# A change to a kernel

A Trainium2 kernel in Tile. Each change is traced through the code before it is run; then its result is given, and at the end why.

## The inputs

From the reference program:

~~~python
kernel_name = 'mk_perceiver_d1_seqx_r2_0d6eca'
~~~

The reference program's inputs, by name, type and shape:

~~~text
x: float32 [1, 256, 512]
ctx_1024: float32 [1, 25088, 512]
L0_xattn_Wq: float32 [512, 512]
L0_xattn_bq: float32 [512]
L0_xattn_Wk: float32 [512, 512]
L0_xattn_bk: float32 [512]
L0_xattn_Wv: float32 [512, 512]
L0_xattn_bv: float32 [512]
L0_attn_w_in: float32 [1536, 512]
L0_attn_kernel_offsets: float32 [16, 16]
L0_attn_kernel_amplitudes: float32 [16, 16]
L0_attn_kernel_sharpness: float32 [16, 16]
L0_ffn_Wg: float32 [512, 8]
L0_ffn_W1: float32 [8, 512, 1024]
L0_ffn_W2: float32 [8, 512, 1024]
L0_ffn_W3: float32 [8, 1024, 512]
~~~

## The kernel

This version passes the check below. Parts that the changes do not touch are left out, as marked.

~~~python
from contextlib import ExitStack
import concourse.bass as bass
import concourse.tile as tile
from concourse import mybir
from concourse._compat import with_exitstack
F32 = mybir.dt.float32
F32R = mybir.dt.float32r
AF = mybir.ActivationFunctionType
ALU = mybir.AluOpType
AX = mybir.AxisListType
PSUM = bass.MemoryType.PSUM
DRAM = bass.MemoryType.DRAM
D = 512
NTOK = 256
NQ = 128
NH = 8
NK = 12544
CB = 512
E = 8
HID = 1024
CAP = 128
NT = E + 1
NM = 256
NREF = 1
SAFE = 2.0**60
NBLK = 29
AH = 16
HD = 32
XSCALE = 0.125
ASCALE = 1.0 / (HD ** 0.5)
EPS = 1e-5
def bias_ap(rep, h, p, p2, more):
    o, base = {0: (1, 127), 1: (0, 128), -1: (0, 127)}[p2 - p]
    row = rep[2 * h + o, 0, :]
    return bass.AP(
        tensor=row.tensor, offset=row.offset + base, ap=[[255, 128], *more, [1, 128]]
    )
def rank_top(nc, pool, lg, tri, mask):
    mine = lg.unsqueeze(2).broadcast_to([128, E, E])
    other = lg.unsqueeze(1).broadcast_to([128, E, E])
    gt = pool.tile([128, E, E], F32, name="ggt", bufs=2)
    nc.vector.tensor_tensor(gt, other, mine, ALU.is_gt)
    eq = pool.tile([128, E, E], F32, name="geq", bufs=2)
    nc.vector.tensor_tensor(eq, other, mine, ALU.is_equal)
    nc.vector.tensor_mul(eq, eq, tri)
    nc.vector.tensor_add(gt, gt, eq)
    rank = pool.tile([128, E], F32, name="grank", bufs=2)
    nc.vector.reduce_sum(rank, gt, axis=AX.X)
    nc.vector.tensor_scalar(mask, rank, 1.5, None, ALU.is_lt)
def combine(nc, pool, lg, mask, comb):
    nm = pool.tile([128, 1], F32, name="gnm", bufs=2)
    nc.vector.tensor_reduce(nm, lg, AX.X, ALU.max, negate=True)
    em = pool.tile([128, E], F32, name="gem", bufs=2)
    nc.scalar.activation(em, lg, AF.Exp, bias=nm)
    nc.vector.tensor_mul(em, em, mask)
    sm = pool.tile([128, 1], F32, name="gsm2", bufs=2)
    nc.vector.reduce_sum(sm, em, axis=AX.X)
    nc.vector.reciprocal(sm, sm)
    nc.vector.tensor_scalar(comb, em, sm, None, ALU.mult)
# ... lines 60 to 67 left out
):
    nc = tc.nc
    out_v = out.rearrange("(i p) c -> i p c", p=2)
    const = ctx.enter_context(tc.tile_pool(name="const", bufs=1))
    fast = ExitStack()
    small = fast.enter_context(tc.tile_pool(name="small", bufs=4))
    dram = ctx.enter_context(tc.tile_pool(name="dram", bufs=2, space=DRAM))
    psp = fast.enter_context(tc.tile_pool(name="psp", bufs=2, space=PSUM))
    aux = {"pool": None, "tag": "av"}
    rawp = fast.enter_context(tc.tile_pool(name="raw", bufs=8))
    blk = fast.enter_context(tc.tile_pool(name="blk", bufs=NBLK))
    def ps_tile(tag, shape=(128, 512)):
        if tag == "pt":
            tag = aux["tag"]
        pool = psp if tag in ("pj", "av") else aux["pool"]
        return pool.tile(list(shape), F32, tag=tag, name=f"ps_{tag}")
    def raw_tile():
        return rawp.tile([128, 512], F32, tag="raw", name="raw")
    def blk_tile(shape=(128, 2, 512), dt=F32R):
        return blk.tile(list(shape), dt, tag="blk", name="blk")
    def r32(ap):
        return ap.bitcast(F32)
    def split(hi, lo, src, eng_hi=None, eng_lo=None):
        (eng_hi or nc.scalar.copy)(hi, src)
        (eng_lo or nc.vector).tensor_sub(lo, src, r32(hi))
    def split_pair(src, eng_hi=None, eng_lo=None):
        t = blk_tile()
        split(t[:, 0, :], t[:, 1, :], src, eng_hi, eng_lo)
        return t[:, 0, :], t[:, 1, :]
    def mm3(ps, lhs, rhs, nk):
        for k in range(nk):
            mm3_step(ps, lhs(k), rhs(k), k == 0, k == nk - 1)
    def mm3_step(ps, lhs, rhs, start, stop):
        (lh, ll), (rh, rl) = lhs, rhs
        for i, (a, b) in enumerate(((lh, rh), (lh, rl), (ll, rh))):
            nc.tensor.matmul(ps, a, b, start=start and i == 0, stop=stop and i == 2)
    tri = const.tile([128, E, E], F32, name="tri")
    lt = const.tile([128, 128], F32, name="lt")
    iota = const.tile([128, CAP], F32, name="iota")
    wg_sb = const.tile([128, 4, E], F32, name="wg_sb")
    ones = const.tile([128, 128], F32, name="ones")
    nc.vector.memset(ones, 1.0)
    bad = const.tile([128, 2], F32, name="bad")
    flag = const.tile([128, 2], mybir.dt.int32, name="flag")
    mhalf = const.tile([128, 1], F32, name="mhalf")
    nc.vector.memset(mhalf, -0.5)
    def layernorm(dst, src):
        st = small.tile([128, nc.vector.BN_STATS_DIM], F32, name="ln_st")
        nc.vector.bn_stats(st, src)
        mv = small.tile([128, nc.vector.BN_AGGR_DIM], F32, name="ln_mv")
        nc.vector.bn_aggr(mv, st)
        ve = small.tile([128, 1], F32, name="ln_ve")
        nc.vector.tensor_scalar(ve, mv[:, 1:2], EPS, None, ALU.add)
        rs = small.tile([128, 1], F32, name="ln_rs")
        nc.gpsimd.tensor_tensor(rs, ve, mhalf, ALU.pow)
        nc.vector.tensor_scalar(dst, src, mv[:, 0:1], rs, ALU.subtract, ALU.mult)
    def turn4(src, tag="pt"):
        pt = ps_tile(tag, (128, 4, 128))
        for c in range(4):
            nc.tensor.transpose(pt[:, c, :], src[:, c * 128 : (c + 1) * 128], ident)
        return pt
    blocks = [(p, t0, min(CB, NK - t0)) for p in range(2) for t0 in range(0, NK, CB)]
    NB = len(blocks)
    xraw = {}
    cx = {}
    def load_chunk(b, c):
        p, t0, n = blocks[b]
        r = raw_tile()
        nc.sync.dma_start(out=r[:, :n], in_=ctxT[p, c * 128 : (c + 1) * 128, t0 : t0 + n])
        xraw[b, c] = r
    def load(b):
        for c in range(4):
            load_chunk(b, c)
    def csplit(b, c, *engs):
        n = blocks[b][2]
        r = xraw.pop((b, c))
        t = blk_tile()
        h, l = t[:, 0, :n], t[:, 1, :n]
        split(h, l, r[:, :n], *engs)
        cx[b, c] = (h, l)
    wraw = {}
    def load_w(nm, src, c):
        wraw[nm, c] = raw_tile()
        nc.sync.dma_start(out=wraw[nm, c], in_=src[c * 128 : (c + 1) * 128, :])
    warm = const.tile([128, 1], F32, name="warm")
# ... lines 153 to 156 left out
    bk_sb = const.tile([128, 4], F32, name="bk_sb")
    nc.sync.dma_start(out=bk_sb, in_=bk)
    x1 = const.tile([128, 2, D], F32, name="x1")
    nc.sync.dma_start(out=x1, in_=x.rearrange("(i p) c -> i p c", p=2))
    ident = const.tile([128, 128], F32, name="ident")
    nc.sync.dma_start(out=ident, in_=ident_d)
    bq_sb = const.tile([128, 4], F32, name="bq_sb")
    nc.sync.dma_start(out=bq_sb, in_=bq)
    ii = const.tile([128, 64], F32, name="ii")
    nc.sync.dma_start(out=ii, in_=ii_d)
    with ExitStack() as xs:
        aux["pool"] = xs.enter_context(tc.tile_pool(name="pss", bufs=1, space=PSUM))
        wp = xs.enter_context(tc.tile_pool(name="xw", bufs=1))
        pp = xs.enter_context(tc.tile_pool(name="pp", bufs=2))
        qd = wp.tile([128, 2, NH, 2, NQ], F32R, name="qd")
# ... lines 172 to 176 left out
        def row_half(g):
            return slice(64 * g, 64 * g + 64)
        def unit_k(b, j):
            n = blocks[b][2]
            s = slice(j * 128, j * 128 + 128)
            ps = ps_tile("pj")
            mm3(ps[:, :n], lambda k: (wk[k][0][:, s], wk[k][1][:, s]), lambda k: cx[b, k], 4)
            return lambda: k_done(ps, b, j)
        def k_done(ps, b, j):
            n = blocks[b][2]
            t = blk_tile()
            for g in range(2):
                r, o = row_half(g), row_half(1 - g)
                bias = bk_sb[r, j : j + 1]
                nc.scalar.activation(t[r, g, :n], ps[r, :n], AF.Identity, bias=bias)
                nc.vector.scalar_tensor_tensor(
                    t[o, g, :n], ps[r, :n], bias, r32(t[r, g, :n]), ALU.add, ALU.subtract
                )
            kt[b, j] = t
        def v_step(ps, b, i, k):
            s = slice(i * 128, i * 128 + 128)
            mm3_step(ps, (cx[b, k][0][:, s], cx[b, k][1][:, s]), wv[k], k == 0, k == 3)
        def v_done(ps, b, i):
            t = blk_tile((128, NH, 2, 64))
            psv = ps.rearrange("t (h d) -> t h d", h=NH)
            split(t[:, :, 0, :], t[:, :, 1, :], psv)
            vt[b, i] = t
        def unit_v(b, i):
            ps = ps_tile("pj")
            for k in range(4):
                v_step(ps, b, i, k)
            return lambda: v_done(ps, b, i)
        def units(b):
            nch = blocks[b][2] // 128
            return [lambda j=j: unit_k(b, j) for j in range(4)] + [
                lambda i=i: unit_v(b, i) for i in range(nch)
            ]
        vps = [ps_tile(t) for t in ("pj", "av", "pj", "av")]
# ... lines 215 to 225 left out
        xn = blk_tile(dt=F32)
        xh = blk_tile((128, 4, NTOK))
        xl = blk_tile((128, 4, NTOK))
# ... lines 229 to 242 left out
            ps = ps_tile("pj", (128, NTOK))
# ... lines 244 to 262 left out
        bias_dram = dram.tile([AH, 2, 256], F32, name="bias_dram", bufs=1)
        bias_rep = dram.tile([AH * 2, 128, 256], F32, name="bias_rep", bufs=1)
        def tisa():
            rel = raw_tile()
            nc.sync.dma_start(out=rel, in_=rel_d.partition_broadcast(128))
            sel = small.tile([128, 2, AH], F32, name="sel", bufs=1)
            nc.sync.dma_start(out=sel, in_=sel_d)
            prm = small.tile([128, 3, 2], F32, name="prm", bufs=1)
            for i, t in enumerate((toff, tamp, tsh)):
                nc.sync.dma_start(
                    out=prm[:, i, :], in_=t.rearrange("(t h) k -> (h k) t", t=2)
                )
            return rel, sel, prm
        def tisa_t(st, t):
            rel, sel, prm = st
            nsh = small.tile([128, 1], F32, name="nsh")
# ... lines 279 to 286 left out
            am = small.tile([128, AH], F32, name="am")
            nc.vector.tensor_scalar(am, sel[:, t, :], prm[:, 1, t : t + 1], None, ALU.mult)
            return am, diff
        def tisa_end(parts):
            psb = ps_tile("av", (AH, 512))
            for t in range(2):
                nc.tensor.matmul(psb, *parts[t], start=(t == 0), stop=(t == 1))
            bsb = raw_tile()[:AH, :]
            nc.vector.tensor_copy(bsb, psb)
            nc.gpsimd.dma_start(out=bias_dram.rearrange("h o m -> h (o m)"), in_=bsb)
            nc.gpsimd.dma_start(
                out=bias_rep,
# ... lines 299 to 305 left out
        def first(b):
            return blocks[b][1] == 0
        def key_max(b):
            p = blocks[b][0]
            mx = small.tile([128, NH], F32, name="mx", bufs=2)
            for j in range(4):
                ps = ps_tile("av", (128, 2, NM))
                k = kt[b, j]
                for g in range(2):
                    for i in range(2):
                        nc.tensor.matmul(
                            ps[:, g, :], qd[:, p, 2 * j + g, i, :], k[:, g, :NM],
                            start=(i == 0), stop=(i == 1),
                        )
                nc.vector.reduce_max(mx[:, 2 * j : 2 * j + 2], ps, axis=AX.X)
            md = dram.tile([NH, NQ], F32, name="md")
            nc.gpsimd.dma_start(out=md.rearrange("h q -> q h"), in_=mx)
            ref[p] = wp.tile([128, NH, NQ], F32, name="ref", bufs=NREF)
            nc.gpsimd.dma_start(out=ref[p], in_=md.partition_broadcast(128))
        def scores(b, j):
# ... lines 326 to 337 left out
            e = pp.tile([128, 4, 2 * NQ], F32, name="e")
# ... lines 339 to 344 left out
        def halves(b, j, e):
            p, t0, n = blocks[b]
            nch = n // 128
            t = pp.tile([128, 4, 2, 2, NQ], F32R, name="ptt")
            ev = e[:, :nch, :].rearrange("t i (h q) -> t i h q", h=2)
            split(t[:, :nch, :, 0, :], t[:, :nch, :, 1, :], ev)
            if first(b) and j == 0:
                lacc[p] = wp.tile([128, NH, NQ], F32, name="lacc")
            l = lacc[p][:, 2 * j : 2 * j + 2, :].rearrange("t h q -> t (h q)")
            u = e[:, 0:2, :]
            if nch == 4:
                u = pp.tile([128, 2, 2 * NQ], F32, name="lsum", bufs=1)
# ... lines 357 to 366 left out
            ps = ps_tile("av", (128, 2, 2 * NQ))
# ... lines 368 to 379 left out
        def add_up(b, j, ps):
            p = blocks[b][0]
            if first(b):
                if j == 0:
                    acc[p] = wp.tile([128, 4, 2, 2 * NQ], F32, name="acc")
                nc.scalar.copy(acc[p][:, j], ps)
            else:
                nc.vector.tensor_add(acc[p][:, j], acc[p][:, j], ps)
        def per_head(ap):
            return ap.unsqueeze(2).broadcast_to([128, NH, 64])
        def heads(ap):
            return ap.rearrange("q (h d) -> q h d", h=NH)
        fin = {}
        def finish_sum(p):
            pl = ps_tile("av", (128, NH))
            for h in range(NH):
                nc.tensor.matmul(
                    pl[:, h : h + 1], lacc[p][:, h, :], ones[:, 0:1], start=True, stop=True
                )
            rl = small.tile([128, NH], F32, name="rl")
            nc.vector.reciprocal(rl, pl)
            fin[p] = rl
            ok = small.tile([128, NH], F32, name="ok")
            nc.vector.tensor_scalar(ok, pl, SAFE, None, ALU.is_le)
            nc.vector.reduce_sum(bad[:, p : p + 1], ok, axis=AX.X)
        def finish(p):
            ps = ps_tile("av")
            for h in range(NH):
                for i in range(2):
                    nc.tensor.matmul(
                        ps[:, h * 64 : h * 64 + 64],
                        acc[p][:, h // 2, h % 2, i * NQ : i * NQ + NQ], ii,
                        start=(i == 0), stop=(i == 1),
                    )
            t = raw_tile()
            nc.vector.tensor_mul(heads(t), heads(ps), per_head(fin.pop(p)))
            nc.vector.tensor_add(x1[:, p, :], x1[:, p, :], t)
        wi = {}
        wi_raw = {}
        sa = {}
        def load_wi(i):
            g, c = divmod(i, 4)
            wi_raw[i] = raw_tile()
            e0 = (0, 2 * D, D)[g]
            nc.sync.dma_start(
                out=wi_raw[i], in_=winT[c * 128 : (c + 1) * 128, e0 : e0 + D]
            )
        def split_wi(i):
            wi[i] = split_pair(wi_raw.pop(i), *((nc.scalar.copy, nc.gpsimd) if i % 2 else ()))
        def pair(g, i):
            return g // 4 * 8 + g % 4 + 4 * i
        def load_bias(i):
            bt = blk_tile((128, 2, 2, 2, 128), F32)
            for p in range(2):
                for p2 in range(2):
                    src = bias_ap(bias_rep, pair(i, 0), p, p2, [[8 * 128 * 256, 2]])
                    nc.sync.dma_start(out=bt[:, :, p, p2, :], in_=src)
            sa["bt", i] = bt
        def sa_norm(p):
            if p == 0:
                sa["xn"] = blk_tile(dt=F32)
            layernorm(sa["xn"][:, p, :], x1[:, p, :])
        def sa_turn(p):
            pt = turn4(sa["xn"][:, p, :])
            t = blk_tile((128, 2, 4, 128))
            split(t[:, 0], t[:, 1], pt)
            sa["x", p] = t
        def sa_proj(p, g):
            t = sa["x", p]
            ps = ps_tile("pj")
            mm3(ps, lambda k: (t[:, 0, k, :], t[:, 1, k, :]), lambda k: wi[4 * g + k], 4)
            if g == 2:
                if p == 0:
                    sa["v"] = blk_tile(dt=F32)
                nc.scalar.copy(sa["v"][:, p, :], ps)
                return
            r = raw_tile()
            if g == 1:
                nc.scalar.mul(r, ps, ASCALE)
            else:
                nc.scalar.copy(r, ps)
            sa["kq", p, g] = r
        def sa_place(p, g):
            pt = turn4(sa.pop(("kq", p, g)))
            s = slice(p * 128, p * 128 + 128)
            h, l = ("kh", "kl") if g == 0 else ("qh", "ql")
            if p == 0:
                sa[h] = blk_tile((128, 4, NTOK))
                sa[l] = blk_tile((128, 4, NTOK))
            split(sa[h][:, :, s], sa[l][:, :, s], pt)
        extra = {}
        def at(b, h, f, *a):
            extra.setdefault((b, h), []).append((f, a))
        def tail_consts():
            nc.sync.dma_start(out=tri, in_=tri_d.partition_broadcast(128))
            nc.sync.dma_start(out=lt, in_=lt_d)
            nc.sync.dma_start(out=iota, in_=iota_d.partition_broadcast(128))
            nc.sync.dma_start(out=wg_sb, in_=wg.rearrange("(c p) e -> p c e", p=128))
# ... lines 478 to 487 left out
        at(NB - 2, 0, sa_norm, 0)
        at(NB - 2, 1, sa_turn, 0)
        for i in range(4):
            at(NB - 2, 0, load_wi, i)
            at(NB - 2, i, split_wi, i)
        for i in range(4, 12):
            at(NB - 2, i // 4, load_wi, i)
            if i < 8:
                at(NB - 1, (i - 4) // 2, split_wi, i)
        for i in range(8):
            at(NB - 1, i // 2, load_bias, i)
        at(NB - 1, 1, sa_proj, 0, 0)
        at(NB - 1, 2, sa_place, 0, 0)
        at(NB - 1, 2, sa_proj, 0, 1)
# ... lines 502 to 530 left out
        add = attend(*pend)
# ... lines 532 to 537 left out
        sa_place(0, 1)
        sa_proj(0, 2)
        sa_turn(1)
        sa_proj(1, 0)
        sa_proj(1, 1)
        sa_place(1, 0)
        sa_place(1, 1)
    with ExitStack() as es:
        aux["pool"] = es.enter_context(tc.tile_pool(name="pst", bufs=2, space=PSUM))
        aux["tag"] = "turn"
        mp = es.enter_context(tc.tile_pool(name="moe", bufs=1))
# ... lines 549 to 559 left out
        def wload(n):
            for t, m, c, g in seq[state["loaded"] : state["loaded"] + n]:
                src = {1: w1, 2: w2, 3: w3}[m]
                cs, gs = slice(c * 128, (c + 1) * 128), slice(g * 512, g * 512 + 512)
                if t < E:
                    src = src[t, cs, gs]
                else:
                    if "top" not in state:
                        state["top"] = nc.values_load(
                            flag[0:1, 1:2], engines=[mybir.EngineType.SP],
                            min_val=0, max_val=E - 1,
                        )
                    src = src[bass.ds(state["top"], 1), cs, gs].rearrange("e p d -> (e p) d")
                r = raw_tile()
                nc.sync.dma_start(out=r, in_=src)
                wrawq.append(r)
            state["loaded"] += n
        def wsplit(n):
            for key in seq[state["split"] : state["split"] + n]:
                i = state["split"]
                wts[key] = split_pair(
                    wrawq.pop(0),
                    nc.vector.tensor_copy if i % 3 == 0 else nc.scalar.copy,
                    nc.gpsimd if i % 2 == 0 else nc.vector,
                )
                state["split"] += 1
                wload(1)
        xf = mp.tile([128, 4, NTOK], F32, name="xf")
        lg = mp.tile([128, 2, E], F32, name="glg")
        mask = mp.tile([128, 2, E], F32, name="mask")
        slot = mp.tile([128, 2, E], F32, name="slot")
        comb = mp.tile([128, 2, E], F32, name="comb")
        sel = mp.tile([128, 2, NT, CAP], F32R, name="gsel")
        selT = mp.tile([128, NT, 2, 128], F32R, name="selT")
        comb2 = mp.tile([128, 2], F32, name="comb2")
        xs = {}
        def route_norm(p):
            if p == 0:
                xs["n"], xs["h"], xs["l"] = blk_tile(dt=F32), blk_tile(), blk_tile()
            layernorm(xs["n"][:, p, :], x1[:, p, :])
        def route_turn(p):
            pt = turn4(xs["n"][:, p, :])
            nc.scalar.copy(xf[:, :, p * 128 : p * 128 + 128], pt)
            split(
                xs["h"][:, p, :], xs["l"][:, p, :], xs["n"][:, p, :],
                nc.vector.tensor_copy, nc.gpsimd,
            )
        def route_rank(p):
            ps = ps_tile("pt", (128, E))
            for c in range(4):
                nc.tensor.matmul(
                    ps, xf[:, c, p * 128 : p * 128 + 128], wg_sb[:, c, :],
                    start=(c == 0), stop=(c == 3),
                )
            nc.vector.tensor_copy(lg[:, p, :], ps)
            rank_top(nc, small, lg[:, p, :], tri, mask[:, p, :])
        def route_slot(p):
            ps = ps_tile("pt", (128, E))
            nc.tensor.matmul(ps, lt, mask[:, p, :], start=True, stop=(p == 0))
            if p == 1:
                nc.tensor.matmul(ps, ones, mask[:, 0, :], start=False, stop=True)
            s = slot[:, p, :]
            nc.vector.scalar_tensor_tensor(s, ps, 1.0, mask[:, p, :], ALU.add, ALU.mult)
            nc.vector.tensor_scalar(s, s, -1.0, None, ALU.add)
        def route_sel(p, tiles):
            for t in tiles:
                nc.vector.tensor_scalar(
                    sel[:, p, t, :], iota, slot[:, p, t : t + 1], None, ALU.is_equal
                )
        def route_comb(p):
            combine(nc, small, lg[:, p, :], mask[:, p, :], comb[:, p, :])
        def route_top():
            ps = ps_tile("pt", (128, E))
            for p in range(2):
                nc.tensor.matmul(ps, ones, mask[:, p, :], start=(p == 0), stop=(p == 1))
            cnt = small.tile([128, E], F32, name="cnt", bufs=1)
            nc.vector.tensor_scalar(cnt, ps, float(E), None, ALU.mult)
            nc.vector.tensor_sub(cnt, cnt, iota[:, :E])
            top = small.tile([128, E], F32, name="top", bufs=1)
            cmax = small.tile([128, 1], F32, name="cmax", bufs=2)
            nc.vector.reduce_max(cmax, cnt, axis=AX.X)
            nc.vector.tensor_scalar(top, cnt, cmax, None, ALU.is_equal)
            topf = small.tile([128, E], F32, name="topf", bufs=1)
            nc.vector.tensor_mul(topf, top, iota[:, :E])
            cmax = small.tile([128, 1], F32, name="cmax", bufs=2)
# ... lines 645 to 647 left out
            tmp = small.tile([128, 2, E], F32, name="gtmp", bufs=1)
            slot2 = small.tile([128, 2], F32, name="slot2", bufs=1)
# ... lines 650 to 658 left out
            over = small.tile([128, 2, E], F32, name="over", bufs=1)
# ... lines 660 to 662 left out
            big = small.tile([128, 1], F32, name="gbig", bufs=1)
            nc.vector.tensor_reduce(big, over, AX.XY, ALU.add)
            out_of = small.tile([128, 1], F32, name="gout", bufs=1)
            nc.vector.reduce_sum(out_of, bad, axis=AX.X)
            nc.vector.tensor_sub(big, big, out_of)
            nc.vector.tensor_scalar(big, big, 2.0 * NH, None, ALU.add)
            tot = ps_tile("pt", (128, 1))
            nc.tensor.matmul(tot, ones, big, start=True, stop=True)
            nc.vector.tensor_copy(flag[:, 0:1], tot)
        with tc.tile_pool(name="sal", bufs=4) as lp:
            lsm = [small.tile([128, AH], F32, name="alsum", bufs=2) for p in range(2)]
            nmx = [small.tile([128, AH], F32, name="anm", bufs=2) for p in range(2)]
            po = {}
            def logits(i):
                p, g = divmod(i, AH // 2)
                ps = ps_tile("s" if i % 2 else "pj", (128, 2, NTOK))
                for j in range(2):
                    h = pair(g, j)
                    r = slice(32 * (h % 4), 32 * (h % 4) + 32)
                    qs = slice(p * 128, p * 128 + 128)
                    q = [sa[n][r, h // 4, qs] for n in ("qh", "ql")]
                    k = [sa[n][r, h // 4, :] for n in ("kh", "kl")]
                    mm3_step(ps[:, j, :], q, k, True, True)
                lt_ = lp.tile([128, 2, NTOK], F32, name="lg")
                for j in range(2):
                    h = pair(g, j)
                    nc.vector.tensor_tensor_reduce(
                        out=lt_[:, j, :], in0=ps[:, j, :],
                        in1=sa["bt", g][:, j, p, :, :].rearrange("q a m -> q (a m)"),
                        scale=-1.0, scalar=3.0e38, op0=ALU.add, op1=ALU.min,
                        accum_out=nmx[p][:, h : h + 1],
                    )
                    nc.scalar.activation(
                        lt_[:, j, :], lt_[:, j, :], AF.Exp, bias=nmx[p][:, h : h + 1],
                        scale=-1.0, accum_out=lsm[p][:, h : h + 1],
                    )
                return lt_
            def weigh(i, lt_):
                pt = turn4(lt_.rearrange("q i m -> q (i m)"))
                t = lp.tile([128, 2, 2, 128], F32, name="aprT", bufs=3)
                cp = nc.scalar.copy if i % 2 else nc.vector.tensor_copy
                cp(t.rearrange("m i a q -> m (i a) q"), pt)
                return t
            def values(i, t):
                p, g = divmod(i, AH // 2)
                if g == 0:
                    po[p] = ps_tile("av")
                for j in range(2):
                    hs = slice(pair(g, j) * HD, (pair(g, j) + 1) * HD)
                    for a in range(2):
                        nc.tensor.matmul(
                            po[p][:, hs], t[:, j, a, :], sa["v"][:, a, hs],
                            start=(a == 0), stop=(a == 1),
                        )
            def sa_done(p):
                rl = small.tile([128, AH], F32, name="arl", bufs=2)
                nc.vector.reciprocal(rl, lsm[p])
                t = lp.tile([128, AH, HD], F32, name="afin", bufs=1)
                nc.vector.tensor_mul(
                    t, po[p].rearrange("q (h d) -> q h d", h=AH),
                    rl.unsqueeze(2).broadcast_to([128, AH, HD]),
                )
                nc.vector.tensor_add(
                    x1[:, p, :], x1[:, p, :], t.rearrange("q h d -> q (h d)")
                )
            NI = AH
            steps = {
                8: [lambda: sa_done(0)],
                9: [lambda: route_norm(0)],
                10: [lambda: route_turn(0)],
                11: [lambda: route_rank(0)],
                12: [lambda: route_slot(0), lambda: route_comb(0)],
                13: [lambda: route_sel(0, range(4))],
                14: [lambda: route_sel(0, range(4, E))],
            }
            wload(8)
            lgs = {i: logits(i) for i in range(3)}
            sa_proj(1, 2)
            ts = {}
            for i in range(NI):
                ts[i] = weigh(i, lgs.pop(i))
                if i + 3 < NI:
                    lgs[i + 3] = logits(i + 3)
                if i > 0:
                    values(i - 1, ts.pop(i - 1))
                wsplit(1 if i < 13 else 0)
                for f in steps.get(i, ()):
                    f()
            values(NI - 1, ts.pop(NI - 1))
            with tc.high_priority(300):
                sa_done(1)
        sa.clear()
        xp = es.enter_context(tc.tile_pool(name="xg", bufs=2))
        hp = es.enter_context(tc.tile_pool(name="hp", bufs=2))
        with tc.high_priority(300):
            route_norm(1)
            route_turn(1)
            route_rank(1)
            route_slot(1)
            route_sel(1, range(3))
        xg = {}
        def gather(g, tags):
            hi = xp.tile([128, 4, 3 * CAP], F32R, name="xgh")
            lo = xp.tile([128, 4, 3 * CAP], F32R, name="xgl")
            xg[g] = hi, lo
            def step(c, i, tag):
                ps = ps_tile(tag, (128, 3 * CAP))
                for p in range(2):
                    nc.tensor.matmul(
                        ps,
                        xs["hl"[i]][:, p, c * 128 : (c + 1) * 128],
                        sel[:, p, 3 * g : 3 * g + 3, :].rearrange("t e s -> t (e s)"),
                        start=(p == 0), stop=(p == 1),
                    )
                (nc.vector.tensor_copy if i else nc.scalar.copy)(xg[g][i][:, c, :], ps)
            return [
                lambda c=c, i=i: step(c, i, tags[(2 * c + i) % len(tags)])
                for c in range(4) for i in range(2)
            ]
        def scatter_prep(t):
            ps = ps_tile("pt", (128, 2, 128))
            for p in range(2):
                nc.tensor.transpose(ps[:, p, :], r32(sel[:, p, t, :]), ident)
            nc.scalar.copy(selT[:, t, :, :], ps)
        hs = {}
        def up(t, g, mid):
            xh, xl = xg[t // 3]
            s = slice((t % 3) * CAP, (t % 3 + 1) * CAP)
            pss = []
            for n, tg in ((1, "pj"), (2, "s")):
                ps = ps_tile(tg)
                mm3(ps, lambda k: (xh[:, k, s], xl[:, k, s]), lambda k: wts.pop((t, n, k, g)), 4)
                pss.append(ps)
                if n == 1:
                    for f in mid:
                        f()
            sl = hp.tile([128, 512], F32, name="sl")
            nc.scalar.activation(sl, pss[0], AF.Silu)
            nc.vector.tensor_mul(sl, sl, pss[1])
            hs[t, g] = sl
        def turn(t, g):
            pt = turn4(hs.pop((t, g)))
            hb = blk_tile((128, 2, 4, CAP))
            split(hb[:, 0], hb[:, 1], pt)
            hs[t, g, "t"] = hb
        def down(t, mid):
            ps = ps_tile("av")
# ... lines 810 to 820 left out
        def scatter(t):
            y = hs.pop((t, "y"))
            for p in range(2):
                ps = ps_tile("av")
                for i in range(2):
                    nc.tensor.matmul(
                        ps, selT[:, t, p, :], y[:, i, :], start=(i == 0), stop=(i == 1)
                    )
                w = comb[:, p, t : t + 1] if t < E else comb2[:, p : p + 1]
                nc.vector.scalar_tensor_tensor(
                    x1[:, p, :], ps, w, x1[:, p, :], ALU.mult, ALU.add
                )
        for f in gather(0, ("pt", "av", "s", "pj")):
            f()
        route_comb(1)
        route_sel(1, range(3, E))
        more = []
        for t in range(NT):
            up(t, 0, [lambda: turn(t - 1, 1)] if t > 0 else [route_top])
# ... lines 840 to 857 left out
    n_bad = nc.values_load(flag[0:1, 0:1], min_val=0, max_val=128 * (2 * NH + 2 * E))
    with tc.If(n_bad > 0):
        general_path(
            tc, x, ctxT, wqT, wkT, wvT, bq_sb, bk_sb, bv, winT, wg_sb, w1, w2, w3,
# ... lines 862 to 866 left out
):
    nc = tc.nc
    with ExitStack() as st:
        wp = st.enter_context(tc.tile_pool(name="gw", bufs=1))
        tp = st.enter_context(tc.tile_pool(name="gt", bufs=2))
        psp = st.enter_context(tc.tile_pool(name="gps", bufs=2, space=PSUM))
        def ps_tile(tag, shape):
            return psp.tile(list(shape), F32, tag=tag, name=f"g_{tag}")
        def load_w(tag, src, nk):
            t = wp.tile([128, nk, src.shape[-1]], F32, tag=tag, name=f"g{tag}")
            nc.sync.dma_start(out=t, in_=src.rearrange("(c p) e -> p c e", p=128))
            return t
        def mm(ps, lhs, rhs, nk):
            for k in range(nk):
                nc.tensor.matmul(ps, lhs(k), rhs(k), start=(k == 0), stop=(k == nk - 1))
        mhalf = wp.tile([128, 1], F32, name="gmhalf")
        nc.vector.memset(mhalf, -0.5)
        xn = wp.tile([128, 2, D], F32, name="gxn")
        xT = wp.tile([128, 4, NTOK], F32, name="gxT")
        def norm_turn():
            for p in range(2):
                bs = tp.tile([128, nc.vector.BN_STATS_DIM], F32, name="gbs")
                nc.vector.bn_stats(bs, x1[:, p, :])
                mv = tp.tile([128, nc.vector.BN_AGGR_DIM], F32, name="gmv")
                nc.vector.bn_aggr(mv, bs)
                rs = tp.tile([128, 2], F32, name="grs")
# ... lines 893 to 903 left out
        bv_sb = wp.tile([128, D], F32, name="gbv")
# ... lines 905 to 907 left out
        qT = wp.tile([128, 4, NTOK], F32, name="gq")
# ... lines 909 to 913 left out
        m = wp.tile([128, NH], F32, name="gm")
        l = wp.tile([128, NH], F32, name="gl")
        o = wp.tile([128, NH, 64], F32, name="go")
        for p in range(2):
# ... lines 918 to 920 left out
            with tc.For_i(0, NK // NM, 1) as blk:
                cx = tp.tile([128, 4, NM], F32, name="gcx")
# ... lines 923 to 926 left out
                kT = tp.tile([128, 4, NM], F32, name="gk")
# ... lines 928 to 932 left out
                v = tp.tile([128, 2, D], F32, name="gv")
# ... lines 934 to 937 left out
                for h in range(NH):
# ... lines 939 to 945 left out
                    t = tp.tile([128, 4], F32, name="gsm")
# ... lines 947 to 953 left out
                    e = tp.tile([128, NM], F32, name="ge")
# ... lines 955 to 963 left out
                    eT = tp.tile([128, 2, NQ], F32, name="geT")
# ... lines 965 to 974 left out
        wi = [load_w(t, winT[:, i * D : (i + 1) * D], 4) for i, t in enumerate("abc")]
        kT = wp.tile([128, 4, NTOK], F32, name="gk2")
# ... lines 977 to 982 left out
        v = wp.tile([128, 2, D], F32, name="gv2")
# ... lines 984 to 987 left out
        for p in range(2):
            for h in range(AH):
                bt = tp.tile([128, 2, 128], F32, name="gbt")
                for p2 in range(2):
                    nc.sync.dma_start(out=bt[:, p2, :], in_=bias_ap(bias_rep, h, p, p2, []))
                r = slice(32 * (h % 4), 32 * (h % 4) + 32)
                ps = ps_tile("s", (128, NTOK))
                nc.tensor.matmul(
# ... lines 996 to 998 left out
                e = tp.tile([128, NTOK], F32, name="ge")
                nc.vector.tensor_add(e, ps, bt.rearrange("q a m -> q (a m)"))
                t = tp.tile([128, 4], F32, name="gsm")
# ... lines 1002 to 1007 left out
                eT = tp.tile([128, 2, 128], F32, name="geT")
# ... lines 1009 to 1016 left out
        comb = wp.tile([128, 2, E], F32, name="gcomb")
        for p in range(2):
            ps = ps_tile("s", (128, E))
            mm(ps, lambda k: xT[:, k, p * 128 : p * 128 + 128], lambda k: wg_sb[:, k, :], 4)
            lg = tp.tile([128, E], F32, name="glg")
            nc.vector.tensor_copy(lg, ps)
            mask = tp.tile([128, E], F32, name="gmask")
            rank_top(nc, tp, lg, tri, mask)
            combine(nc, tp, lg, mask, comb[:, p, :])
        for e in range(E):
            a1, a2, a3 = load_w("a", w1[e], 4), load_w("b", w2[e], 4), load_w("c", w3[e], 8)
            hT = tp.tile([128, 8, NTOK], F32, name="ghT", bufs=1)
# ... lines 1029 to 1042 left out
def _layouts(inputs):
# ... lines 1044 to 1048 left out
    for o in range(2):
        r[o] = 255 - 2 * np.arange(256) - o
    sel = np.zeros((128, 2, AH), np.float32)
    for t in range(2):
        for i in range(128):
# ... lines 1054 to 1082 left out
def kernel(**inputs):
# ... lines 1084 to 1088 left out
    for name, a in _layouts(inputs).items():
        arrays[f"in_{name}"] = a
        args.append(
            nc.dram_tensor(f"in_{name}", a.shape, mybir.dt.from_np(a.dtype), kind="ExternalInput").ap()
        )
    out = nc.dram_tensor("out_0", (NTOK, D), F32, kind="ExternalOutput").ap()
# ... lines 1095 to 1099 left out
~~~

## The check

Each version is built for the chip and then run in the instruction-level simulator with its race detector on. The run must end, and the outputs must be finite and agree with the reference within bounds. A version can fail by a data race, a semaphore race, a deadlock, NaN or inf, wrong values, a read of memory that it has not written, or a refusal by the build. The simulator fills memory that was never written with NaN and refuses most reads of bytes that still belong to an earlier tile. Tile gives a tile its slot at its first write; tiles of one tag take their slots in the order in which the code first writes them, while other ready work may be reordered; a deadlock over slots is found when the kernel is built.

## Change 1, to the kernel above

~~~diff
--- before.py
+++ after.py
@@ -29,12 +29,11 @@
 XSCALE = 0.125
 ASCALE = 1.0 / (HD ** 0.5)
 EPS = 1e-5
-def bias_ap(rep, h, p, p2, more):
-    o, base = {0: (1, 127), 1: (0, 128), -1: (0, 127)}[p2 - p]
+def bias_ap(rep, h, p, p2, by_query, more):
+    o, base = {0: (1, 127), 1: (0, 128), -1: (0, 127)}[p - p2]
     row = rep[2 * h + o, 0, :]
-    return bass.AP(
-        tensor=row.tensor, offset=row.offset + base, ap=[[255, 128], *more, [1, 128]]
-    )
+    part, free = ([1, 128], [255, 128]) if by_query else ([255, 128], [1, 128])
+    return bass.AP(tensor=row.tensor, offset=row.offset + base, ap=[part, *more, free])
 def rank_top(nc, pool, lg, tri, mask):
     mine = lg.unsqueeze(2).broadcast_to([128, E, E])
     other = lg.unsqueeze(1).broadcast_to([128, E, E])
@@ -107,7 +106,7 @@
     wg_sb = const.tile([128, 4, E], F32, name="wg_sb")
     ones = const.tile([128, 128], F32, name="ones")
     nc.vector.memset(ones, 1.0)
-    bad = const.tile([128, 2], F32, name="bad")
+    bad = const.tile([128, 4], F32, name="bad")
     flag = const.tile([128, 2], mybir.dt.int32, name="flag")
     mhalf = const.tile([128, 1], F32, name="mhalf")
     nc.vector.memset(mhalf, -0.5)
@@ -292,7 +291,9 @@
             for t in range(2):
                 nc.tensor.matmul(psb, *parts[t], start=(t == 0), stop=(t == 1))
             bsb = raw_tile()[:AH, :]
-            nc.vector.tensor_copy(bsb, psb)
+            bm = small.tile([AH, 1], F32, name="bm", bufs=1)
+            nc.vector.reduce_max(bm, psb, axis=AX.X)
+            nc.vector.tensor_scalar(bsb, psb, bm, None, ALU.subtract)
             nc.gpsimd.dma_start(out=bias_dram.rearrange("h o m -> h (o m)"), in_=bsb)
             nc.gpsimd.dma_start(
                 out=bias_rep,
@@ -425,48 +426,49 @@
                 out=wi_raw[i], in_=winT[c * 128 : (c + 1) * 128, e0 : e0 + D]
             )
         def split_wi(i):
-            wi[i] = split_pair(wi_raw.pop(i), *((nc.scalar.copy, nc.gpsimd) if i % 2 else ()))
-        def pair(g, i):
-            return g // 4 * 8 + g % 4 + 4 * i
+            wi[i] = split_pair(wi_raw.pop(i), nc.scalar.copy, nc.gpsimd)
         def load_bias(i):
             bt = blk_tile((128, 2, 2, 2, 128), F32)
-            for p in range(2):
-                for p2 in range(2):
-                    src = bias_ap(bias_rep, pair(i, 0), p, p2, [[8 * 128 * 256, 2]])
-                    nc.sync.dma_start(out=bt[:, :, p, p2, :], in_=src)
+            for p2 in range(2):
+                for p in range(2):
+                    src = bias_ap(bias_rep, 2 * i, p, p2, False, [[2 * 128 * 256, 2]])
+                    nc.sync.dma_start(out=bt[:, :, p2, p, :], in_=src)
             sa["bt", i] = bt
         def sa_norm(p):
             if p == 0:
                 sa["xn"] = blk_tile(dt=F32)
             layernorm(sa["xn"][:, p, :], x1[:, p, :])
         def sa_turn(p):
-            pt = turn4(sa["xn"][:, p, :])
-            t = blk_tile((128, 2, 4, 128))
-            split(t[:, 0], t[:, 1], pt)
-            sa["x", p] = t
-        def sa_proj(p, g):
-            t = sa["x", p]
+            if p == 0:
+                sa["xh"] = blk_tile((128, 4, NTOK))
+                sa["xl"] = blk_tile((128, 4, NTOK))
+            s = slice(p * 128, p * 128 + 128)
+            split(sa["xh"][:, :, s], sa["xl"][:, :, s], turn4(sa["xn"][:, p, :]))
+        def sa_v(p):
+            s = slice(p * 128, p * 128 + 128)
             ps = ps_tile("pj")
-            mm3(ps, lambda k: (t[:, 0, k, :], t[:, 1, k, :]), lambda k: wi[4 * g + k], 4)
-            if g == 2:
-                if p == 0:
-                    sa["v"] = blk_tile(dt=F32)
-                nc.scalar.copy(sa["v"][:, p, :], ps)
-                return
-            r = raw_tile()
-            if g == 1:
-                nc.scalar.mul(r, ps, ASCALE)
-            else:
-                nc.scalar.copy(r, ps)
-            sa["kq", p, g] = r
-        def sa_place(p, g):
-            pt = turn4(sa.pop(("kq", p, g)))
-            s = slice(p * 128, p * 128 + 128)
-            h, l = ("kh", "kl") if g == 0 else ("qh", "ql")
-            if p == 0:
-                sa[h] = blk_tile((128, 4, NTOK))
-                sa[l] = blk_tile((128, 4, NTOK))
-            split(sa[h][:, :, s], sa[l][:, :, s], pt)
+            mm3(ps, lambda k: (sa["xh"][:, k, s], sa["xl"][:, k, s]), lambda k: wi[8 + k], 4)
+            nc.scalar.copy(sa["v", p][:, :, :HD], ps.rearrange("t (h d) -> t h d", h=AH))
+        def sa_ones():
+            for p in range(2):
+                sa["v", p] = blk_tile((128, AH, 2 * HD), F32)
+                nc.gpsimd.memset(sa["v", p][:, :, HD:], 1.0)
+        def sa_kq(j, g):
+            if j == 0:
+                sa[g, 0] = blk_tile((128, 4, NTOK))
+                sa[g, 1] = blk_tile((128, 4, NTOK))
+            s = slice(j * 128, j * 128 + 128)
+            ps = ps_tile("pj", (128, NTOK))
+            mm3(
+                ps,
+                lambda k: (wi[4 * g + k][0][:, s], wi[4 * g + k][1][:, s]),
+                lambda k: (sa["xh"][:, k, :], sa["xl"][:, k, :]),
+                4,
+            )
+            hi, lo = sa[g, 0][:, j, :], sa[g, 1][:, j, :]
+            f = ASCALE if g else 1.0
+            nc.scalar.mul(hi, ps, f)
+            nc.vector.scalar_tensor_tensor(lo, ps, f, r32(hi), ALU.mult, ALU.subtract)
         extra = {}
         def at(b, h, f, *a):
             extra.setdefault((b, h), []).append((f, a))
@@ -487,18 +489,13 @@
         at(half, 0, finish, 0)
         at(NB - 2, 0, sa_norm, 0)
         at(NB - 2, 1, sa_turn, 0)
-        for i in range(4):
-            at(NB - 2, 0, load_wi, i)
-            at(NB - 2, i, split_wi, i)
-        for i in range(4, 12):
-            at(NB - 2, i // 4, load_wi, i)
-            if i < 8:
-                at(NB - 1, (i - 4) // 2, split_wi, i)
+        for i in range(12):
+            at(NB - 2 + i // 8, i % 8 // 2, load_wi, i)
+        for i in range(8):
+            at(NB - 2 + (i + 2) // 8, (i + 2) % 8 // 2, split_wi, i)
         for i in range(8):
             at(NB - 1, i // 2, load_bias, i)
-        at(NB - 1, 1, sa_proj, 0, 0)
-        at(NB - 1, 2, sa_place, 0, 0)
-        at(NB - 1, 2, sa_proj, 0, 1)
+        at(NB - 1, 3, sa_ones)
         key_max(0)
         pend = None
         evac = []
@@ -535,13 +532,10 @@
         for i in range(8, 12):
             split_wi(i)
         sa_norm(1)
-        sa_place(0, 1)
-        sa_proj(0, 2)
         sa_turn(1)
-        sa_proj(1, 0)
-        sa_proj(1, 1)
-        sa_place(1, 0)
-        sa_place(1, 1)
+        sa_v(0)
+        for g in range(2):
+            sa_kq(0, g)
     with ExitStack() as es:
         aux["pool"] = es.enter_context(tc.tile_pool(name="pst", bufs=2, space=PSUM))
         aux["tag"] = "turn"
@@ -665,101 +659,85 @@
             out_of = small.tile([128, 1], F32, name="gout", bufs=1)
             nc.vector.reduce_sum(out_of, bad, axis=AX.X)
             nc.vector.tensor_sub(big, big, out_of)
-            nc.vector.tensor_scalar(big, big, 2.0 * NH, None, ALU.add)
+            nc.vector.tensor_scalar(big, big, 2.0 * (NH + AH), None, ALU.add)
             tot = ps_tile("pt", (128, 1))
             nc.tensor.matmul(tot, ones, big, start=True, stop=True)
             nc.vector.tensor_copy(flag[:, 0:1], tot)
         with tc.tile_pool(name="sal", bufs=4) as lp:
-            lsm = [small.tile([128, AH], F32, name="alsum", bufs=2) for p in range(2)]
-            nmx = [small.tile([128, AH], F32, name="anm", bufs=2) for p in range(2)]
             po = {}
-            def logits(i):
-                p, g = divmod(i, AH // 2)
-                ps = ps_tile("s" if i % 2 else "pj", (128, 2, NTOK))
-                for j in range(2):
-                    h = pair(g, j)
-                    r = slice(32 * (h % 4), 32 * (h % 4) + 32)
-                    qs = slice(p * 128, p * 128 + 128)
-                    q = [sa[n][r, h // 4, qs] for n in ("qh", "ql")]
-                    k = [sa[n][r, h // 4, :] for n in ("kh", "kl")]
-                    mm3_step(ps[:, j, :], q, k, True, True)
-                lt_ = lp.tile([128, 2, NTOK], F32, name="lg")
-                for j in range(2):
-                    h = pair(g, j)
-                    nc.vector.tensor_tensor_reduce(
-                        out=lt_[:, j, :], in0=ps[:, j, :],
-                        in1=sa["bt", g][:, j, p, :, :].rearrange("q a m -> q (a m)"),
-                        scale=-1.0, scalar=3.0e38, op0=ALU.add, op1=ALU.min,
-                        accum_out=nmx[p][:, h : h + 1],
-                    )
-                    nc.scalar.activation(
-                        lt_[:, j, :], lt_[:, j, :], AF.Exp, bias=nmx[p][:, h : h + 1],
-                        scale=-1.0, accum_out=lsm[p][:, h : h + 1],
-                    )
-                return lt_
-            def weigh(i, lt_):
-                pt = turn4(lt_.rearrange("q i m -> q (i m)"))
-                t = lp.tile([128, 2, 2, 128], F32, name="aprT", bufs=3)
-                cp = nc.scalar.copy if i % 2 else nc.vector.tensor_copy
-                cp(t.rearrange("m i a q -> m (i a) q"), pt)
-                return t
-            def values(i, t):
-                p, g = divmod(i, AH // 2)
-                if g == 0:
-                    po[p] = ps_tile("av")
-                for j in range(2):
-                    hs = slice(pair(g, j) * HD, (pair(g, j) + 1) * HD)
-                    for a in range(2):
+            def logits(h):
+                r, j = slice(32 * (h % 4), 32 * (h % 4) + 32), h // 4
+                ps = ps_tile("s", (128, 2, NTOK))
+                for c in range(2):
+                    k = [sa[0, i][r, j, c * 128 : c * 128 + 128] for i in range(2)]
+                    q = [sa[1, i][r, j, :] for i in range(2)]
+                    mm3_step(ps[:, c, :], k, q, True, True)
+                e = lp.tile([128, 2, NTOK], F32, name="lg")
+                bt = sa["bt", h // 2][:, h % 2].rearrange("m c a q -> m c (a q)")
+                nc.vector.tensor_add(e, ps, bt)
+                nc.scalar.activation(e, e, AF.Exp)
+                return e
+            def values(h, e):
+                if h % 8 == 0:
+                    for p in range(2):
+                        po[p] = ps_tile("av" if h else "turn", (128, 8, 2 * HD))
+                for p in range(2):
+                    for c in range(2):
                         nc.tensor.matmul(
-                            po[p][:, hs], t[:, j, a, :], sa["v"][:, a, hs],
-                            start=(a == 0), stop=(a == 1),
+                            po[p][:, h % 8, :], e[:, c, p * 128 : p * 128 + 128],
+                            sa["v", c][:, h, :], start=(c == 0), stop=(c == 1),
                         )
-            def sa_done(p):
-                rl = small.tile([128, AH], F32, name="arl", bufs=2)
-                nc.vector.reciprocal(rl, lsm[p])
-                t = lp.tile([128, AH, HD], F32, name="afin", bufs=1)
+            def sa_done(p, g):
+                l = po[p][:, :, HD]
+                rl = small.tile([128, 8], F32, name="arl", bufs=2)
+                nc.vector.reciprocal(rl, l)
+                t = lp.tile([128, 8, HD], F32, name="afin", bufs=2)
                 nc.vector.tensor_mul(
-                    t, po[p].rearrange("q (h d) -> q h d", h=AH),
-                    rl.unsqueeze(2).broadcast_to([128, AH, HD]),
-                )
-                nc.vector.tensor_add(
-                    x1[:, p, :], x1[:, p, :], t.rearrange("q h d -> q (h d)")
-                )
-            NI = AH
-            steps = {
-                8: [lambda: sa_done(0)],
-                9: [lambda: route_norm(0)],
-                10: [lambda: route_turn(0)],
-                11: [lambda: route_rank(0)],
-                12: [lambda: route_slot(0), lambda: route_comb(0)],
-                13: [lambda: route_sel(0, range(4))],
-                14: [lambda: route_sel(0, range(4, E))],
-            }
+                    t, po[p][:, :, :HD], rl.unsqueeze(2).broadcast_to([128, 8, HD])
+                )
+                xs_ = x1[:, p, 256 * g : 256 * g + 256]
+                nc.vector.tensor_add(xs_, xs_, t.rearrange("q h d -> q (h d)"))
+                ok = small.tile([128, 8], F32, name="aok", bufs=2)
+                nc.vector.tensor_scalar(ok, l, SAFE, None, ALU.is_le)
+                nc.vector.scalar_tensor_tensor(ok, l, 1.0 / SAFE, ok, ALU.is_ge, ALU.mult)
+                nc.vector.reduce_sum(okc[:, 2 * p + g : 2 * p + g + 1], ok, axis=AX.X)
+            okc = small.tile([128, 4], F32, name="okc", bufs=1)
             wload(8)
-            lgs = {i: logits(i) for i in range(3)}
-            sa_proj(1, 2)
-            ts = {}
-            for i in range(NI):
-                ts[i] = weigh(i, lgs.pop(i))
-                if i + 3 < NI:
-                    lgs[i + 3] = logits(i + 3)
-                if i > 0:
-                    values(i - 1, ts.pop(i - 1))
-                wsplit(1 if i < 13 else 0)
-                for f in steps.get(i, ()):
-                    f()
-            values(NI - 1, ts.pop(NI - 1))
+            es_ = {}
+            for h in range(AH):
+                es_[h] = logits(h)
+                if h == 0:
+                    sa_v(1)
+                if h % 4 == 1 and h < 12:
+                    for g in range(2):
+                        sa_kq(h // 4 + 1, g)
+                if h > 1:
+                    values(h - 2, es_.pop(h - 2))
+                if h == 10:
+                    for p in range(2):
+                        sa_done(p, 0)
+                if h < 13:
+                    wsplit(1)
+            values(AH - 2, es_.pop(AH - 2))
+            values(AH - 1, es_.pop(AH - 1))
             with tc.high_priority(300):
-                sa_done(1)
+                for p in range(2):
+                    sa_done(p, 1)
+            nc.vector.tensor_add(bad[:, 2:4], okc[:, 0:2], okc[:, 2:4])
         sa.clear()
         xp = es.enter_context(tc.tile_pool(name="xg", bufs=2))
         hp = es.enter_context(tc.tile_pool(name="hp", bufs=2))
         with tc.high_priority(300):
-            route_norm(1)
-            route_turn(1)
-            route_rank(1)
-            route_slot(1)
-            route_sel(1, range(3))
+            for p in range(2):
+                route_norm(p)
+            for p in range(2):
+                route_turn(p)
+            for p in range(2):
+                route_rank(p)
+            for p in range(2):
+                route_slot(p)
+            for p in range(2):
+                route_sel(p, range(3))
         xg = {}
         def gather(g, tags):
             hi = xp.tile([128, 4, 3 * CAP], F32R, name="xgh")
@@ -832,8 +810,10 @@
                 )
         for f in gather(0, ("pt", "av", "s", "pj")):
             f()
-        route_comb(1)
-        route_sel(1, range(3, E))
+        for p in range(2):
+            route_comb(p)
+        for p in range(2):
+            route_sel(p, range(3, E))
         more = []
         for t in range(NT):
             up(t, 0, [lambda: turn(t - 1, 1)] if t > 0 else [route_top])
@@ -855,7 +835,7 @@
         scatter(NT - 1)
         nc.sync.dma_start(out=out_v, in_=x1)
     fast.close()
-    n_bad = nc.values_load(flag[0:1, 0:1], min_val=0, max_val=128 * (2 * NH + 2 * E))
+    n_bad = nc.values_load(flag[0:1, 0:1], min_val=0, max_val=128 * (2 * NH + 2 * AH + 2 * E))
     with tc.If(n_bad > 0):
         general_path(
             tc, x, ctxT, wqT, wkT, wvT, bq_sb, bk_sb, bv, winT, wg_sb, w1, w2, w3,
@@ -989,7 +969,9 @@
             for h in range(AH):
                 bt = tp.tile([128, 2, 128], F32, name="gbt")
                 for p2 in range(2):
-                    nc.sync.dma_start(out=bt[:, p2, :], in_=bias_ap(bias_rep, h, p, p2, []))
+                    nc.sync.dma_start(
+                        out=bt[:, p2, :], in_=bias_ap(bias_rep, h, p, p2, True, [])
+                    )
                 r = slice(32 * (h % 4), 32 * (h % 4) + 32)
                 ps = ps_tile("s", (128, NTOK))
                 nc.tensor.matmul(
@@ -1047,7 +1029,7 @@
     rel = np.arange(512).reshape(2, 256)
     r = np.empty((2, 256), np.float32)
     for o in range(2):
-        r[o] = 255 - 2 * np.arange(256) - o
+        r[o] = 2 * np.arange(256) + o - 255
     sel = np.zeros((128, 2, AH), np.float32)
     for t in range(2):
         for i in range(128):
~~~

### Trace

1. Hunks in order.
- `bias_ap`: table key `p - p2`; new `by_query` swaps the partition and free strides.
- `bad` grows to [128, 4].
- `tisa_end`: new `bm` [16, 1]; `bsb = psb - bm`.
- `split_wi` always uses GpSimd for the low half; `load_bias` uses heads `2i, 2i+1`; new `sa_turn`, `sa_v`, `sa_ones`, `sa_kq` with `blk` tiles `xh`, `xl`, two `v`, four q/k.
- Schedule: `load_wi`, `split_wi` retimed; `sa_ones` at (NB-1, 3).
- Tail of the `xs` block: `sa_v(0)`, `sa_kq(0, g)`.
- `route_top` constant 2(NH+AH).
- Self-attention loop: transposed logits in PSUM tag "s", `po` in "turn" then "av", `sa_done(p, g)`, `okc`, write of `bad[:, 2:4]`.
- Routing for both `p` moved after the loop; `route_comb`, `route_sel` for both.
- `max_val` of `n_bad`; `general_path` passes `by_query=True`; `_layouts` flips the sign of `r`.

2. Is the bias right after the sign flip? Token index is `2i + p`. With `by_query=False`, partition m (key) and free q read replica m at flat `base + 255m + q`, which is column `base + q - m`.
- p = p2: o=1, base 127, r = 2(127+q-m)+1-255 = 2(q-m).
- p-p2 = 1: r = 2(128+q-m)-255 = 2(q-m)+1.
- p-p2 = -1: r = 2(q-m)-1.
All equal query minus key. The old code at p2-p = 1 gave 255-2(128+m-q) = 2(q-m)-1, the same quantity. Columns span 0..255. The head step `2*128*256` skips two rows of `bias_rep`, one head. `bt` is [m, head, p2, p, q] and `logits` reads it as "m c (a q)", matching `ps[:, c, :]` with 256 query columns. Subtracting `bm` is constant per head and cancels in the softmax. `reduce_max` and `tensor_scalar` take one PSUM tensor each.

3. The `by_query=True` pattern `[[1,128],[255,128]]` has a strided last dimension: 128×128 element descriptors over 16 engines, 1024 each, far below 65,535. The last flat index is 128+127+255·127 = 32640, inside one 32768-element row block. The passing kernel already has element-wise DMA patterns, in the loads of `prm` and the store into `md`.

4. Weight schedule. `load_wi`: i=0,1 at (NB-2,0), up to 6,7 at (NB-2,3); 8,9 at (NB-1,0); 10,11 at (NB-1,1). `split_wi`: 0,1 at (NB-2,1), up to 4,5 at (NB-2,3); 6,7 at (NB-1,0). Each split follows its load. Raw tiles 8..11 stay held until the tail split, as before, and the four `kq` raw tiles are gone.

5. `sa_v`/`sa_ones`. `sa["v", p]` is [128,16,64] fp32, 4096 bytes, one `blk` slot. The memset covers `[:, :, 32:]`, `sa_v` covers `[:, :, :32]`. `sa_v(1)` is traced at h=0; `values(0)` first reads it at h=2. `sa_kq(j+1)` is traced at h=1,5,9, ahead of `logits(4)`, `(8)`, `(12)`. In `sa_kq`, `hi = f*ps` and `lo = f*ps - hi`, weights as lhsT, giving features on partitions; g=0 is k (columns 2D), g=1 is q, 8..11 is v.

6. `blk` count, 29 slots. At h=0 the live tiles are 12 `wi`, 8 `bt`, `xh`, `xl`, 2 `v`, 4 q/k: 28. `wsplit(1)` at h=0 takes the 29th. `sa_v(1)`, traced earlier, frees four `wi`; `bt` tiles free one per two heads. Through h=9, nine more splits have been asked before `sa_kq(3)` completes: frees available by then are 4 `wi` plus `bt0..4`, and the split at h=9 is traced after `sa_kq(3, g)`, which frees ten more (8 `wi`, `xh`, `xl`). At h=8: splits 0..8 need 9 slots, available 1+4+4 = 9 (`bt3` freed by `logits(7)`), plus nothing blocking `logits(8)`. This closes. During block NB-1 the persistent set is `xn`, `xh`, `xl`, 8 `wi`, up to 8 `bt`, 2 `v` = 21, plus `kt`, `vt` of the last block; the old set was 20 or so (`xn`, `x0`, 8 `wi`, 8 `bt`, `kh`, `kl`). The loop lines are left out, so this total cannot be formed.

7. PSUM `po` rotation. `values(0)` at h=2 takes two "turn" tiles, [128,8,64] fp32, 2048 bytes, one bank each. Each head group uses `start=(c==0)` and ends before the next begins, so clearing bank bits leaves finished data alone. `values(8)` runs at h=10, because `if h > 1: values(h - 2, ...)`. There `h % 8 == 0` holds, so `po[0]` and `po[1]` are rebound to fresh "av" tiles, and only head slot 0 (columns 0..63) is written.

8. Which `po` does `sa_done(p, 0)` read? In the loop body `if h == 10: sa_done(p, 0)` comes after `values(h - 2)`, that is after `values(8)`. `sa_done` looks up `po[p]` when it is traced, so it gets the new "av" tile, not the "turn" tile holding heads 0..7. `l = po[p][:, :, HD]` reads column 32 of all eight slots; slots 1..7 are written only by `values(9)`..`values(15)`, traced later and so ordered after this read. The first instruction, `nc.vector.reciprocal(rl, l)`, reads seven elements per partition that this tile has never written. The "av" banks held earlier tiles (`finish` output, attention accumulators of [128,2,256]) across the whole bank, so those bytes still belong to an earlier tile, and the simulator refuses such a read. Heads 0..7 are complete after `values(7)` at h=9; the call at h=10 is one trip late. This happens on every schedule.

9. The unread "turn" tiles release after their last write, so no slot cycle arises there. "s" has two slots, each drained by `tensor_add`; `lg` has four buffers with at most three live.

10. Row tiles in `logits`: each head has its own "s" tile, and both `c` groups use the same rows `r`. Consecutive heads alternate banks; the third head reuses a slot only after the `tensor_add` release. No collision follows.

11. Flag arithmetic. `bad[:, 2:4]` sums to `okc` total 32 when all pass; `bad[:, 0:2]` sums to 16; constant 2(8+16) = 48 matches. `bad[:, 2:4]` is written before `route_top` reads it. `route_slot(1)` reads `mask[:, 0]`, written by `route_rank(0)` earlier; `gather(0)` needs only `sel` tiles 0..2, written for both `p`.

12. Weighing. The certain fault is step 8: a read of PSUM bytes not written under the new `po` tile. A build refusal from the strided DMA of step 3 or a slot deadlock from step 6 would come earlier but neither is shown by the printed lines. Were the read admitted, wrong values or the fallback path would follow, but the stale-tile refusal comes first. The forecast is a failure by reading memory that still holds another tile's data.

Verdict before the run: it reads memory that it has not written, or goes out of bounds (chance of passing: 4 in 100).

### Result

The version read memory that it had not written, or went out of bounds.

~~~text
RuntimeError: Attempt to read data for psum tensor ps_av_14625 (id: 841) accessed memory that's potentially conflicting with
  - ps_av_14194 (line 82, id: 816)
~~~

## Trying a fix

Step 8 found this fault. `ps_av_14625` is the fresh "av" tile that `values(8)` binds to `po[p]` before `sa_done(p, 0)` at h = 10 reads it; `ps_av_14194` is the earlier tile whose bytes remain. The call must follow `values(7)` and precede that rebinding.

~~~diff
--- before.py
+++ after.py
@@ -714,5 +714,5 @@
                 if h > 1:
                     values(h - 2, es_.pop(h - 2))
-                if h == 10:
+                if h == 9:
                     for p in range(2):
                         sa_done(p, 0)
~~~

At h = 9 `values(7)` has just written the last head slot, and `po` still names the two "turn" tiles, so all eight slots and their ones columns are complete. The last group is read after `values(15)` and needs no change. No new tile is added. The slot count of `blk` closes at 29 at h = 8. What remains is a numerical or fallback fault that the refused read hid, including in lines left out. Chance of passing: 88 in 100.

The patched version passed the check.

The run confirms that moving `sa_done(p, 0)` to h = 9 cures the fault. The patched version was not run on a chip. It adds no order that the data does not need and gives up no part of the change; only the place of the call among the vector work differs. The pass also rules out, for the checked inputs, the hidden fault that the forecast left open. Keying `po` by head group as well as `p` would be another place to mend.

## Why change 1 failed

The rule comes from the code: `sa_done` looks up `po[p]` when it is traced, so it must be traced before `values` rebinds that entry. Before the change, `values(8)` bound `po[1]` while `sa_done(0)` read `po[0]`, so the key kept the two groups apart.

The sums that `sa_done(p, 0)` reads on a chip would be wrong too (not run). The Trainium skill's page "PSUM — Partial Sum Buffer" states that a group's first matmul clears bits, not data, so stale bytes would be read. Columns 0..255 of `x1` would lose heads 0..7. The `SAFE` test on those stale sums might divert the run to `general_path`.

The trace in hindsight. Steps 7 and 8 decided it.

Step 6 miscounts: "nine more splits" before `sa_kq(3)` should be eight more, at h=1..8, since the h=9 split is traced after it. Its later count of 9 slots needed and 9 available holds.

Step 5 is wrong on one detail: by `e0 = (0, 2 * D, D)[g]`, the k weights (g=0) come from column 0 and the q weights (g=1) from column 2D. The verdict does not depend on it.

The first result shows that the build accepted the strided DMA pattern of step 3 and found no slot deadlock, which settles step 6's open total for that version; the pass shows the same for the patched version. Step 8's account of which earlier tiles filled the "av" banks rested partly on the left-out `attend`; the message confirms only an earlier "av" tile.

To carry over. When a loop rebinds a dictionary entry such as `po[p]` to a new tile on certain trips, work out with real trip numbers which tile each later reader gets. A lagged call like `values(h - 2)` must not rebind the entry before the previous group's finishing step is traced.
